# Pairing the x-row loads and rebalancing the key-square loads on the SP queue of the Flamingo block kernel

A Trainium2 kernel in raw Bass, reviewed for correctness before it was run.

## The reference

~~~python
import numpy as np
import jax
import jax.numpy as jnp
def _softmax(x, axis=-1):
    return jax.nn.softmax(x, axis=axis)
def _gelu(x):
    return jax.nn.gelu(x, approximate=True)
def _silu(x):
    return jax.nn.silu(x)
def _sigmoid(x):
    return jax.nn.sigmoid(x)
def _layernorm(x, axis=-1, eps=1e-05):
    m = jnp.mean(x, axis=axis, keepdims=True)
    v = jnp.var(x, axis=axis, keepdims=True)
    return (x - m) / jnp.sqrt(v + eps)
def _scatter_add(tgt, idx, src, axis=0):
    return tgt.at[idx].add(src)
def _segment_sum(src, seg, n):
    return jax.ops.segment_sum(src, seg, n)
kernel_name = 'mk_flamingo_gated_d1_seqx_r4_fa5512'
def setup_inputs(seed: int=0):
    np.random.seed(seed)
    _w = jnp.asarray
    def _rec_inputs():
        import jax
        import jax.numpy as jnp
        _rk = jax.random.key(seed)
        x = -0.0003929 + 0.9999 * jax.random.normal(jax.random.fold_in(_rk, 1), (64, 256, 256), jnp.float32)
        _lenS = 256 - jax.random.randint(jax.random.fold_in(_rk, 7), (64,), 0, max(1, 256 // 4) + 1, jnp.int32)
        _lenS2 = 77 - jax.random.randint(jax.random.fold_in(_rk, 8), (64,), 0, max(1, 77 // 4) + 1, jnp.int32)
        _ctx_1024P = jax.random.normal(jax.random.fold_in(_rk, 11), (64, 16, 256), jnp.float32)
        _ctx_1024c = jax.random.dirichlet(jax.random.fold_in(_rk, 511), 0.3 * jnp.ones((16,), jnp.float32), (64, 77))
        _ctx_1024t = jnp.einsum('bsk,bkd->bsd', _ctx_1024c, _ctx_1024P)
        _ctx_1024t = _ctx_1024t * jax.lax.rsqrt(jnp.mean(jnp.square(_ctx_1024t)) + 1e-12) * 0.953939
        ctx_1024 = 2.81802e-05 + 1.00001 * (_ctx_1024t + 0.3 * jax.random.normal(jax.random.fold_in(_rk, 611), (64, 77, 256), jnp.float32))
        _validS = jnp.arange(256)[None, :] < _lenS[:, None]
        _validS2 = jnp.arange(77)[None, :] < _lenS2[:, None]
        _causal = jnp.tril(jnp.ones((256, 256), dtype=bool))
        mask_BxSxS2_ik0 = jnp.where(jnp.broadcast_to(_validS2[:, None, :], (64, 256, 77)), 0, 1).astype(jnp.int32)
        _g = jax.random.normal(jax.random.fold_in(_rk, 9001), (2, 1), jnp.float32)
        _g = jnp.sign(_g) * jnp.maximum(jnp.abs(_g), 1.0) + (_g == 0) * 1.0
        g_xattn = _g[0]
        g_ffn = _g[1]
        return (x, ctx_1024, mask_BxSxS2_ik0, g_xattn, g_ffn)
    x, ctx_1024, mask_BxSxS2_ik0, g_xattn, g_ffn = _rec_inputs()
    def _L0_xattn_setup():
        import jax, jax.numpy as jnp
        import numpy as np
        NEG = -1000000000.0
        key = jax.random.key(seed)
        k1, k2, k3, k4 = jax.random.split(key, 4)
        B, Sq, Sk, D = (8, 512, 512, 256)
        query = jax.random.normal(k1, (B, Sq, D), dtype=jnp.float32)
        memories = jax.random.normal(k2, (B, Sk, D), dtype=jnp.float32)
        mask = jax.random.randint(k3, (B, Sq, Sk), 0, 2).astype(jnp.int32)
        W = jax.random.normal(k4, (D, D), dtype=jnp.float32) * (1.0 / np.sqrt(D))
        b = jnp.zeros((D,), dtype=jnp.float32)
        return {'query': query, 'memories': memories, 'mask': mask, 'W': W, 'b': b}
    _L0_xattn_all = _L0_xattn_setup()
    _L0_xattn_in = {k: v for k, v in _L0_xattn_all.items() if k in ('W', 'b')}
    del _L0_xattn_all
    def _L0_ffn_setup():
        import jax, jax.numpy as jnp
        import numpy as np
        key = jax.random.key(seed)
        kx, kw = jax.random.split(key)
        x = jax.random.normal(kx, (32, 1024, 256), dtype=jnp.float32)
        weight = jax.random.normal(kw, (256, 256), dtype=jnp.float32) * 0.01
        return {'x': x, 'weight': weight}
    _L0_ffn_all = _L0_ffn_setup()
    _L0_ffn_in = {k: v for k, v in _L0_ffn_all.items() if k in ('weight',)}
    del _L0_ffn_all
    return {'x': x, 'ctx_1024': ctx_1024, 'mask_BxSxS2_ik0': mask_BxSxS2_ik0, 'g_xattn': g_xattn, 'g_ffn': g_ffn, 'L0_xattn_W': _L0_xattn_in['W'], 'L0_xattn_b': _L0_xattn_in['b'], 'L0_ffn_weight': _L0_ffn_in['weight']}
def reference(x, ctx_1024, mask_BxSxS2_ik0, g_xattn, g_ffn, L0_xattn_W, L0_xattn_b, L0_ffn_weight):
    import jax
    import jax.numpy as jnp
    def _L0_xattn_ref(query, memories, mask, W, b):
        import jax, jax.numpy as jnp
        import numpy as np
        NEG = -1000000000.0
        q = jnp.einsum('bsd,od->bso', query, W) + b
        add_mask = (1.0 - mask.astype(q.dtype)) * NEG
        attn_logits = jnp.einsum('bqd,bkd->bqk', q, memories) + add_mask
        attn_weights = jax.nn.softmax(attn_logits, axis=-1)
        attn_outputs = jnp.einsum('bqk,bkd->bqd', attn_weights, memories)
        return attn_outputs
    def _L0_ffn_ref(x, weight):
        import jax, jax.numpy as jnp
        import numpy as np
        b_weight = jnp.sign(weight)
        return jnp.einsum('bsi,oi->bso', x, b_weight)
    x = x + jnp.tanh(g_xattn[0]) * _L0_xattn_ref(_layernorm(x, axis=-1), ctx_1024, mask_BxSxS2_ik0, L0_xattn_W, L0_xattn_b)
    x = x + jnp.tanh(g_ffn[0]) * _L0_ffn_ref(_layernorm(x, axis=-1), L0_ffn_weight)
    return x
_drawn_inputs = setup_inputs
def setup_inputs(seed=0):
    import zlib
    import numpy as np
    out = dict(_drawn_inputs(seed))
    spreads = {'L0_xattn_b': (0.0, 0.1)}
    factors = {}
    for name, (base, spread) in spreads.items():
        noise = np.random.default_rng([zlib.crc32(name.encode()), seed]).standard_normal(out[name].shape)
        drawn = base * np.exp(spread * noise) if base else spread * noise
        out[name] = jnp.asarray(drawn.astype(out[name].dtype))
    for name, factor in factors.items():
        out[name] = (out[name] * factor).astype(out[name].dtype)
    return out
~~~

## The kernel before

This version failed with a data race:

~~~text
RaceCondition: Single-core race (core 0)
WRITE(ctx_sq) without proper synchronization with prior op READ(ctx_sq) which is DVE instruction #58, but this WRITE is only synchronized with DVE instructions through #54. The current op is SDMA packets on HWDGE queue of SP (qSPDynamicHW) engines 0,1,2,3,4,5,6,7,8,9,10,11,12,13,14,15 (#31 on engine 0).
Prior Instruction I-1654 : DVE StreamTranspose out=[dt.float32@ctx_t_set+320:[[640, 128], [32, 5], [160, 2], [1, 32]]] in=[dt.float32@ctx_sq_set+320:[[640, 128], [64, 5], [1, 2], [2, 32]]]  update:S[keys_done]+=2
Current Instruction I-91 :  SP DMACopy out=[dt.float32@ctx_sq_set+320:[[640, 32], [64, 5], [1, 64]]] in=[dt.float32@in_ctx_1024_dram_set+197120:[[256, 32], [8192, 5], [1, 64]]] queue=qSPDynamicHW mode=Copy oob_is_err=True cce_op=AluOpType.bypass single_packet=False ant_dge_precooked=True  update:S[sq_loaded1]+=16
~~~

~~~python
from contextlib import ExitStack
import concourse.bass as bass
from concourse import mybir
F32 = mybir.dt.float32
F32R = mybir.dt.float32r
I32 = mybir.dt.int32
ALU = mybir.AluOpType
ACT = mybir.ActivationFunctionType
AX = mybir.AxisListType
P = 128
B = 32
N = 8
R = 4
AHEAD = 5
EPS = 1e-5
ROOT = 16.0
NEG = -1e9
DMA = 16
def flamingo_block(nc: bass.Bass, x: bass.AP, ctx: bass.AP, mask: bass.AP, g_xattn: bass.AP,
                   g_ffn: bass.AP, w_q: bass.AP, b_q: bass.AP, w_ffn: bass.AP, out: bass.AP):
    NB, S, D = x.shape
    K = ctx.shape[1]
    T = S // P
    C = D // P
    assert ROOT * ROOT == D and T == 2 and C == 2 and K <= P and NB % N == 0 and 2 * C * K <= 512 and T * D <= 512
    x_rows = x.rearrange("b (p j) d -> b p j d", j=T)
    out_rows = out.rearrange("b (p j) d -> b p j d", j=T)
    mask_pairs = mask.rearrange("b (p j) k -> p b j k", j=T)
    ctx_keys = ctx.rearrange("b k d -> k b d")
    G = P // B
    H = -(-2 * K // B)
    ctx_cols = ctx.rearrange("b k (i e) -> i (b k) e", i=G)
    wq_rows = w_q.rearrange("(p c) i -> p c i", c=C)
    with ExitStack() as stack:
        def sb(name, shape, dt=F32):
            return stack.enter_context(nc.sbuf_tensor(name, shape, dt))
        def ps(name, shape):
            return stack.enter_context(nc.psum_tensor(name, shape, F32))
        def sem(name):
            return stack.enter_context(nc.semaphore(name))
        ident = sb("ident", [P, P])
        ident_r = sb("ident_r", [P, P], F32R)
        wq_raw = sb("wq_raw", [P, C, D])
        wq_c = sb("wq_c", [P, C, D])
        wf_raw = sb("wf_raw", [P, C, D])
        wf_neg = sb("wf_neg", [P, C, D])
        wf_sign = sb("wf_sign", [P, C, D])
        wf_c = sb("wf_c", [P, C, D])
        wf_t = sb("wf_t", [P, C, D], F32R)
        row_sum = sb("row_sum", [P, 2 * C])
        row_mean = sb("row_mean", [P, 2 * C])
        bq_col = sb("bq_col", [P, C])
        g_raw = sb("g_raw", [P, 2])
        g_tanh = sb("g_tanh", [P, 2])
        gate_ffn = sb("gate_ffn", [P, T])
        minus_half = sb("minus_half", [P, 2, T])
        eps = sb("eps", [P, 2, T])
        one = sb("one", [P, T])
        first_exp = sb("first_exp", [P, T])
        wq_copy = sb("wq_copy", [P, D])
        x_in = sb("x_in", [P, N, T, D])
        mask_in = sb("mask_in", [P, N, T, K], I32)
        ctx_v = sb("ctx_v", [K, N, D])
        ctx_sq = sb("ctx_sq", [P, 2, H, B, C])
        ctx_t = sb("ctx_t", [P, 2, C, H * B])
        m_sb = sb("m_sb", [P, C, R, K])
        xs = sb("xs", [P, R, T, D])
        xs_r = sb("xs_r", [P, 2, T, D], F32R)
        x_t = sb("x_t", [P, 2, C, S])
        neg_mask = sb("neg_mask", [P, 2, T, K])
        neg_l = sb("neg_l", [P, 2, T, K])
        neg_max = sb("neg_max", [P, R, T])
        prob = sb("prob", [P, 2, T, K])
        prob_sum = sb("prob_sum", [P, R, T])
        recip = sb("recip", [P, R, T])
        p_t = sb("p_t", [K, 2, S])
        x1 = sb("x1", [P, R, T, D])
        x1_hi = sb("x1_hi", [P, 2, C, S], F32R)
        x1_lo = sb("x1_lo", [P, 2, C, S], F32R)
        st = sb("st", [P, R, 2, T, 3])
        ve = sb("ve", [P, R, 2, T])
        rstd = sb("rstd", [P, R, 2, T])
        mr1 = sb("mr1", [P, R, T])
        shift1 = sb("shift1", [P, R, T])
        c2 = sb("c2", [P, R, T])
        ffn_scaled = sb("ffn_scaled", [P, 2, D])
        y = sb("y", [P, R, T, D])
        xt_ps = ps("xt_ps", [P, C, S])
        ctx_ps = ps("ctx_ps", [P, 512])
        l_ps = ps("l_ps", [P, 512])
        pt_ps = ps("pt_ps", [P, 512])
        pv_ps = ps("pv_ps", [P, T, D])
        x1t_ps = ps("x1t_ps", [P, C, S])
        ffn_ps = [ps(f"ffn_ps{j}", [P, 512]) for j in range(T)]
        wq_loaded = sem("wq_loaded")
        bq_loaded = sem("bq_loaded")
        gates_loaded = sem("gates_loaded")
        wf_loaded = sem("wf_loaded")
        ident_ready = sem("ident_ready")
        half_ready = sem("half_ready")
        ident_r_ready = sem("ident_r_ready")
        gate_ready = sem("gate_ready")
        tanh_ready = sem("tanh_ready")
        prep_step = sem("prep_step")
        wq_mean_done = sem("wq_mean_done")
        wq_sum_done = sem("wq_sum_done")
        wq_ready = sem("wq_ready")
        wf_ready = sem("wf_ready")
        wft_psum = sem("wft_psum")
        wft_ready = sem("wft_ready")
        x_loaded = [sem(f"x_loaded{r}") for r in range(N)]
        mask_loaded = [sem(f"mask_loaded{h}") for h in range(N // 2)]
        ctx_loaded = [sem(f"ctx_loaded{h}") for h in range(N // 2)]
        y_stored = [sem(f"y_stored{r}") for r in range(R)]
        stats1_done = sem("stats1_done")
        ve_done = sem("ve_done")
        rstd_done = sem("rstd_done")
        mr1_done = sem("mr1_done")
        shift1_done = sem("shift1_done")
        xs0_done = sem("xs0_done")
        xs1_done = sem("xs1_done")
        xs_moved = [sem(f"xs_moved{i}") for i in range(2)]
        negmask_done = sem("negmask_done")
        xt_psum = sem("xt_psum")
        xt_done = sem("xt_done")
        xt_half_done = sem("xt_half_done")
        l_psum = sem("l_psum")
        logits_done = sem("logits_done")
        exp_done = sem("exp_done")
        pt_psum = sem("pt_psum")
        pt_done = sem("pt_done")
        recip_done = sem("recip_done")
        pv_psum = sem("pv_psum")
        x1_done = sem("x1_done")
        stats2_done = sem("stats2_done")
        c2_done = sem("c2_done")
        x1t_psum = sem("x1t_psum")
        hi_done = sem("hi_done")
        lo_done = sem("lo_done")
        ffn_psum = sem("ffn_psum")
        ffn_scaled_done = sem("ffn_scaled_done")
        y_done = sem("y_done")
        y_last_done = sem("y_last_done")
        sq_loaded = [sem(f"sq_loaded{h}") for h in range(2)]
        keys_psum = sem("keys_psum")
        keys_done = sem("keys_done")
        m_psum = sem("m_psum")
        m_done = sem("m_done")
        def at_least(eng, s, value):
            if not isinstance(value, int) or value > 0:
                eng.wait_ge(s, value)
        def landed(t0, n, ring=N):
            return t0 * (DMA // ring) + DMA * (n // ring + 1)
        def squares(t0, n):
            return not isinstance(t0, int) or 6 <= t0 + n < NB - 2
        def sq_landed(t0, n):
            return t0 * (G * DMA // 4) + G * DMA * (n // 4 - (n % 4 == 0))
        def norm1_at(n):
            return (n - 3) % R
        def norm2_at(n):
            return (n + 2) % R
        def moves(t0, n):
            return not isinstance(t0, int) or MOVE_FIRST <= t0 + n < MOVE_END
        def moved(t0, n):
            return t0 * (DMA // 2) + DMA * ((n - MOVE_FIRST) // 2 + 1)
        def exists(t0, n):
            return not isinstance(t0, int) or 0 <= t0 + n < NB
        FIRST = N
        LAST = NB - N
        END = NB + 3
        MOVE_FIRST = 6
        MOVE_END = NB - 4
        def pipeline(eng, slot, begin=0):
            for t in range(begin, FIRST):
                slot(t - t % N, t % N)
            with eng.Fori(FIRST // N, LAST // N) as group:
                for r in range(N):
                    slot(group * N, r)
            for t in range(LAST, END):
                slot(t - t % N, t % N)
        block = stack.enter_context(nc.Block())
        @block.sync
        def _(sp):
            def load_x(t0, n):
                sp.dma_start(x_in[:, n % N], x_rows[t0 + n]).then_inc(x_loaded[n % N], DMA)
            def load_mask(t0, n):
                i = n % N
                sp.dma_start(mask_in[:, i:i + 2],
                             mask_pairs[:, bass.ds(t0 + n, 2)]).then_inc(mask_loaded[i // 2], DMA)
            def load_ctx(t0, n):
                i = n % N
                sp.dma_start(ctx_v[:, i:i + 2],
                             ctx_keys[:, bass.ds(t0 + n, 2)]).then_inc(ctx_loaded[i // 2], DMA)
            def load_squares(t0, n, groups):
                h = n // 2 % 2
                for i in groups:
                    keys = ctx_cols[i][bass.ds((t0 + n) * K, H * B)].rearrange("(h s) e -> s h e", s=B)
                    sp.dma_start(ctx_sq[i * B:(i + 1) * B, h].rearrange("p h r c -> p h (r c)"),
                                 keys).then_inc(sq_loaded[h], DMA)
            def move_xs(t0, n):
                i = n % 2
                sp.wait_ge(xs0_done, t0 + n + 1)
                sp.wait_ge(xs1_done, t0 + n + 1)
                sp.dma_start(xs_r[:, i].bitcast(F32), xs[:, n % R]).then_inc(xs_moved[i], DMA)
            load_x(0, 0)
            load_ctx(0, 0)
            load_x(0, 1)
            load_x(0, 2)
            load_mask(0, 0)
            load_ctx(0, 2)
            load_x(0, 3)
            sp.dma_start(wf_raw[:], w_ffn.rearrange("(c p) i -> p c i", c=C)).then_inc(wf_loaded, DMA)
            load_x(0, 4)
            load_mask(0, 2)
            def slot(t0, r):
                t = t0 + r
                if moves(t0, r + 2):
                    move_xs(t0, r + 2)
                if exists(t0, r + AHEAD):
                    at_least(sp, x1_done, t - 2)
                    load_x(t0, r + AHEAD)
                if r % 2 == 0 and exists(t0, r + 4):
                    at_least(sp, pv_psum, t - 2)
                    at_least(sp, negmask_done, t - 2)
                    load_ctx(t0, r + 4)
                    load_mask(t0, r + 4)
                if r % 2 == 0 and exists(t0, r + 6) and squares(t0, r + 6):
                    at_least(sp, keys_done, t + 4 if not isinstance(t, int) or t > 4 else 0)
                    load_squares(t0, r + 6, range(1))
                if r % 2 == 1 and exists(t0, r + 5) and squares(t0, r + 5):
                    load_squares(t0, r + 5, range(1, G))
                if exists(t0, r - 3):
                    i = (r - 3) % R
                    sp.wait_ge(y_done, t - 2)
                    sp.wait_ge(y_last_done, t - 2)
                    sp.dma_start(out_rows[t - 3], y[:, i]).then_inc(y_stored[i], DMA)
            pipeline(sp, slot)
            for i in range(R):
                sp.wait_ge(y_stored[i], DMA * (NB // R))
        @block.gpsimd
        def _(pool):
            pool.memset(ident[:], 0.0).then_inc(ident_ready, 1)
            pool.memset(one[:], 1.0 / ROOT).then_inc(half_ready, 1)
            pool.memset(minus_half[:], -0.5).then_inc(half_ready, 1)
            pool.memset(eps[:], D * EPS).then_inc(half_ready, 1)
            pool.wait_ge(ident_ready, 1)
            pool.affine_select(out=ident[:], in_=ident[:], compare_op=ALU.not_equal, fill=1.0, base=0,
                               pattern=[[-1, P]], channel_multiplier=1).then_inc(ident_ready, 1)
            pool.wait_ge(half_ready, 3)
            def add_eps(i, kinds):
                pool.tensor_tensor(ve[:, i, kinds], st[:, i, kinds, :, 2], eps[:, kinds], ALU.add).then_inc(ve_done, 1)
            def power(i, kinds, k):
                pool.wait_ge(ve_done, k)
                pool.tensor_tensor(rstd[:, i, kinds], ve[:, i, kinds], minus_half[:, kinds],
                                   ALU.pow).then_inc(rstd_done, 1)
            def shift(n):
                i = norm1_at(n)
                pool.tensor_tensor(mr1[:, n % R], st[:, i, 0, :, 1], rstd[:, i, 0], ALU.mult).then_inc(mr1_done, 1)
            def shift_end(n, k):
                pool.wait_ge(mr1_done, k)
                pool.tensor_tensor(shift1[:, n % R], one[:], mr1[:, n % R], ALU.subtract).then_inc(shift1_done, 1)
            def negmask(n):
                pool.tensor_scalar(neg_mask[:, n % 2], mask_in[:, n % N], -1.0, NEG, ALU.add,
                                   ALU.mult).then_inc(negmask_done, 1)
            def norm1(n):
                pool.wait_ge(stats1_done, n + 1)
                add_eps(norm1_at(n), slice(0, 1))
                power(norm1_at(n), slice(0, 1), n + 1)
            def norm1_scaled(n):
                norm1(n)
                pool.wait_ge(rstd_done, n + 1)
                shift(n)
                shift_end(n, n - 1)
            norm1(0)
            norm1(1)
            pool.wait_ge(mask_loaded[0], DMA)
            negmask(0)
            negmask(1)
            norm1_scaled(2)
            norm1_scaled(3)
            pool.wait_ge(mask_loaded[1], DMA)
            pool.wait_ge(logits_done, 1)
            negmask(2)
            norm1_scaled(4)
            def last_sum(t0, n):
                i = n % R
                pool.wait_ge(ffn_scaled_done, t0 + n + 1)
                if exists(t0, n - R):
                    pool.wait_ge(y_stored[i], landed(t0, n - R, R))
                pool.tensor_tensor(y[:, i, T - 1], ffn_scaled[:, n % 2], x1[:, i, T - 1],
                                   ALU.add).then_inc(y_last_done, 1)
            def mask_there(t0, n):
                pool.wait_ge(mask_loaded[n % N // 2], landed(t0, n))
                pool.wait_ge(logits_done, t0 + n - 1)
            def slot(t0, r):
                t = t0 + r
                kinds = slice(0 if exists(t0, r + 3) else 1, 2 if exists(t0, r - 2) else 1)
                late = isinstance(t, int) and t == 2
                if late:
                    mask_there(t0, r + 1)
                    negmask(r + 1)
                    pool.wait_ge(gate_ready, 2)
                if exists(t0, r + 3):
                    pool.wait_ge(stats1_done, t + 4)
                if exists(t0, r - 2):
                    pool.wait_ge(stats2_done, t - 1)
                if kinds.start < kinds.stop:
                    add_eps(r % R, kinds)
                    power(r % R, kinds, t + 4)
                    pool.wait_ge(rstd_done, t + 4)
                if exists(t0, r + 3):
                    shift(r + 3)
                if exists(t0, r - 2):
                    pool.tensor_tensor(c2[:, (r - 2) % R], rstd[:, r % R, 1], gate_ffn[:],
                                       ALU.mult).then_inc(c2_done, 1)
                if exists(t0, r + 3):
                    shift_end(r + 3, t + 2)
                if exists(t0, r + 1) and not late:
                    mask_there(t0, r + 1)
                if exists(t0, r - 3):
                    last_sum(t0, r - 3)
                if exists(t0, r + 1) and not late:
                    negmask(r + 1)
            pipeline(pool, slot, 2)
        @block.scalar
        def _(act):
            def scale_rows(t0, n):
                act.wait_ge(shift1_done, t0 + n - 1)
                act.wait_ge(x_loaded[n % N], landed(t0, n))
                at_least(act, xt_psum, t0 + n - 3)
                for j, done in enumerate((xs0_done, xs1_done)):
                    act.activation(xs[:, n % R, j], x_in[:, n % N, j], ACT.Identity,
                                   scale=rstd[:, norm1_at(n), 0, j:j + 1],
                                   bias=shift1[:, n % R, j:j + 1]).then_inc(done, 1)
            def keys_step(pair, count):
                act.wait_ge(keys_psum, count)
                act.activation(ctx_t[:, pair, :, 0:2 * K], ctx_ps[:, 0:C * 2 * K].rearrange("p (c k) -> p c k", c=C),
                               ACT.Copy).then_inc(keys_done, 2)
            def m_step(c, pair, count, psum=ctx_ps):
                act.wait_ge(m_psum, count)
                act.activation(m_sb[:, c, 2 * pair:2 * pair + 2],
                               psum[:, 0:2 * K].rearrange("p (b k) -> p b k", b=2),
                               ACT.Copy, scale=-ROOT).then_inc(m_done, 1)
            def transposed_half(n):
                act.wait_ge(xt_psum, n + 1)
                act.activation(x_t[:, n, 0], xt_ps[:, 0], ACT.Identity, bias=one[:, 0:1]).then_inc(xt_done, 1)
            act.dma_start(wq_raw[:], wq_rows).then_inc(wq_loaded, DMA)
            act.dma_start(bq_col[:], b_q.rearrange("(p c) -> p c", c=C)).then_inc(bq_loaded, DMA)
            act.wait_ge(half_ready, 3)
            act.activation(first_exp[:], one[:], ACT.Exp)
            act.dma_start(g_raw[:, 0:1], g_xattn.partition_broadcast(P)).then_inc(gates_loaded, DMA)
            act.dma_start(g_raw[:, 1:2], g_ffn.partition_broadcast(P)).then_inc(gates_loaded, DMA)
            act.wait_ge(wq_loaded, DMA)
            act.activation(wq_copy[:], wq_raw[:, 1], ACT.Copy,
                           accum_out=row_sum[:, 1:2]).then_inc(wq_sum_done, 1)
            keys_step(0, 1)
            act.wait_ge(wq_mean_done, C)
            act.activation(wq_c[:, 1], wq_raw[:, 1], ACT.Identity, bias=row_mean[:, 1:2]).then_inc(wq_ready, 1)
            m_step(0, 0, 1)
            m_step(1, 0, 2, pt_ps)
            transposed_half(0)
            def exps(t0, n):
                act.wait_ge(logits_done, t0 + n + 1)
                at_least(act, pt_psum, t0 + n - 1)
                for j in range(T):
                    ins = act.activation(prob[:, n % 2, j], neg_l[:, n % 2, j], ACT.Exp, scale=-1.0,
                                         bias=neg_max[:, n % R, j:j + 1],
                                         accum_out=prob_sum[:, n % R, j:j + 1])
                ins.then_inc(exp_done, 1)
            def transposed_p(t0, n):
                act.wait_ge(pt_psum, t0 + n + 1)
                at_least(act, pv_psum, t0 + n - 1)
                act.activation(p_t[:, n % 2], pt_ps[0:K, 0:S], ACT.Copy,
                               scale=g_tanh[0:K, 0:1]).then_inc(pt_done, 1)
            def transposed_x(t0, n):
                act.wait_ge(xt_psum, t0 + n + 1)
                at_least(act, l_psum, t0 + n - 1)
                act.activation(x_t[:, n % 2], xt_ps[:], ACT.Copy).then_inc(xt_done, 1)
            def scaled_ffn(t0, n):
                act.wait_ge(c2_done, t0 + n + 1)
                act.wait_ge(ffn_psum, t0 + n + 1)
                at_least(act, y_last_done, t0 + n - 1)
                act.activation(ffn_scaled[:, n % 2], ffn_ps[T - 1][:, 0:D], ACT.Copy,
                               scale=c2[:, n % R, T - 1:T]).then_inc(ffn_scaled_done, 1)
            def high(t0, n):
                act.wait_ge(x1t_psum, t0 + n + 1)
                at_least(act, ffn_psum, t0 + n - 1)
                act.activation(x1_hi[:, n % 2], x1t_ps[:], ACT.Copy).then_inc(hi_done, 1)
            transposed_half(1)
            exps(0, 0)
            keys_step(1, 2)
            act.wait_ge(gates_loaded, 2 * DMA)
            act.activation(g_tanh[:], g_raw[:], ACT.Tanh).then_inc(tanh_ready, 1)
            scale_rows(0, 2)
            act.wait_ge(tanh_ready, 1)
            transposed_p(0, 0)
            transposed_x(0, 2)
            exps(0, 1)
            m_step(0, 1, 3)
            m_step(1, 1, 4, ffn_ps[1])
            scale_rows(0, 3)
            def slot(t0, r):
                t = t0 + r
                second = isinstance(t, int) and t == 2
                third = isinstance(t, int) and t == 3
                if exists(t0, r - 1):
                    transposed_p(t0, r - 1)
                if second:
                    high(t0, 0)
                    act.wait_ge(wft_psum, 1)
                    for i in range(C):
                        ins = act.activation(wf_t[:, i], ffn_ps[i][:, 0:D], ACT.Copy)
                    ins.then_inc(wft_ready, 1)
                if r % 2 == 0 and exists(t0, r + 2) and not squares(t0, r + 2):
                    keys_step((r // 2 + 1) % 2, 3 if t < 4 else 4)
                if second:
                    scale_rows(t0, 4)
                if exists(t0, r + 1):
                    transposed_x(t0, r + 1)
                if third:
                    high(t0, 1)
                if exists(t0, r - 3):
                    scaled_ffn(t0, r - 3)
                if exists(t0, r - 2) and not second and not third:
                    high(t0, r - 2)
                if third:
                    scale_rows(t0, 5)
                if exists(t0, r):
                    exps(t0, r)
                if r % 2 == 0 and exists(t0, r + 2):
                    m_step(0, (r // 2 + 1) % 2, t + 3)
                if r % 2 == 1 and exists(t0, r + 1):
                    m_step(1, (r // 2 + 1) % 2, t + 3)
                if exists(t0, r + 3) and not second:
                    scale_rows(t0, r + 3)
            pipeline(act, slot, 2)
        @block.vector
        def _(dve):
            def moments(src, i, k, kind, done):
                dve.bn_stats(st[:, k, kind].rearrange("p j s -> p (j s)"),
                             src[:, i].rearrange("p j d -> p d j")).then_inc(done, 1)
            def stats1(t0, n):
                dve.wait_ge(x_loaded[n % N], landed(t0, n))
                at_least(dve, mr1_done, t0 + n - 5)
                moments(x_in, n % N, norm1_at(n), 0, stats1_done)
            step = [0]
            def prepared(ins):
                step[0] += 1
                ins.then_inc(prep_step, 1)
                return step[0]
            def scale_rows(n):
                i = norm1_at(n)
                dve.wait_ge(rstd_done, n + 1)
                for j, done in enumerate((xs0_done, xs1_done)):
                    dve.tensor_scalar(xs[:, n, j], x_in[:, n, j], st[:, i, 0, j:j + 1, 1],
                                      rstd[:, i, 0, j:j + 1], ALU.subtract, ALU.mult).then_inc(done, 1)
            def transposed_half(n):
                dve.wait_ge(xt_psum, n + 1)
                dve.tensor_scalar(x_t[:, n, 1], ffn_ps[0][:, 0:S], 1.0 / ROOT, None, ALU.add).then_inc(xt_half_done, 1)
            stats1(0, 0)
            dve.wait_ge(ident_ready, 2)
            dve.tensor_copy(ident_r[:], ident[:]).then_inc(ident_r_ready, 1)
            dve.wait_ge(wq_loaded, DMA)
            dve.wait_ge(prep_step, prepared(dve.tensor_reduce(row_sum[:, 0:1], wq_raw[:, 0], AX.X, ALU.add)))
            dve.wait_ge(bq_loaded, DMA)
            dve.wait_ge(wq_sum_done, 1)
            for c in range(C):
                dve.tensor_scalar(row_mean[:, c:c + 1], row_sum[:, c:c + 1], bq_col[:, c:c + 1], -1.0 / D,
                                  ALU.subtract, ALU.mult).then_inc(wq_mean_done, 1)
            dve.wait_ge(wq_mean_done, C)
            dve.tensor_scalar(wq_c[:, 0], wq_raw[:, 0], row_mean[:, 0:1], None, ALU.add).then_inc(wq_ready, 1)
            stats1(0, 1)
            scale_rows(0)
            transposed_half(0)
            scale_rows(1)
            stats1(0, 2)
            def signs():
                dve.wait_ge(wf_loaded, DMA)
                dve.wait_ge(prep_step, prepared(dve.tensor_scalar(wf_neg[:], wf_raw[:], 0.0, None, ALU.is_lt)))
                return prepared(dve.scalar_tensor_tensor(out=wf_sign[:], in0=wf_raw[:], scalar=0.0, in1=wf_neg[:],
                                                         op0=ALU.is_gt, op1=ALU.subtract))
            def sign_sums(k):
                dve.wait_ge(prep_step, k)
                return prepared(dve.tensor_reduce(row_sum[:, C:2 * C], wf_sign[:], AX.X, ALU.add))
            def centred_signs(k):
                dve.wait_ge(prep_step, k)
                dve.wait_ge(prep_step, prepared(dve.tensor_scalar(row_mean[:, C:2 * C], row_sum[:, C:2 * C],
                                                                  1.0 / D, None, ALU.mult)))
                for c in range(C):
                    ins = dve.tensor_scalar(wf_c[:, c], wf_sign[:, c], row_mean[:, C + c:C + c + 1], None,
                                            ALU.subtract)
                ins.then_inc(wf_ready, 1)
                dve.wait_ge(tanh_ready, 1)
                for j in range(T):
                    dve.tensor_scalar(gate_ffn[:, j:j + 1], g_tanh[:, 1:2], ROOT, None, ALU.mult).then_inc(gate_ready, 1)
            def logits_there(t):
                dve.wait_ge(l_psum, t + 1)
                dve.wait_ge(negmask_done, t + 1)
            def prob_recip(t0, n):
                dve.wait_ge(exp_done, t0 + n + 1)
                dve.reciprocal(recip[:, n % R], prob_sum[:, n % R]).then_inc(recip_done, 1)
            def logits(n):
                for j in range(T):
                    ins = dve.tensor_tensor_reduce(out=neg_l[:, n % 2, j], in0=l_ps[:, j * K:(j + 1) * K],
                                                   in1=neg_mask[:, n % 2, j], scale=1.0, scalar=3.0e38,
                                                   op0=ALU.add, op1=ALU.min,
                                                   accum_out=neg_max[:, n % R, j:j + 1])
                ins.then_inc(logits_done, 1)
            def residual1(t0, n):
                i = n % R
                dve.wait_ge(pv_psum, t0 + n + 1)
                dve.wait_ge(recip_done, t0 + n + 1)
                at_least(dve, y_last_done, t0 + n - 3)
                for j in range(T):
                    ins = dve.scalar_tensor_tensor(out=x1[:, i, j], in0=pv_ps[:, j], scalar=recip[:, i, j:j + 1],
                                                   in1=x_in[:, n % N, j], op0=ALU.mult, op1=ALU.add)
                ins.then_inc(x1_done, 1)
            def first_sum(t0, n):
                i = n % R
                dve.wait_ge(ffn_psum, t0 + n + 1)
                dve.wait_ge(c2_done, t0 + n + 1)
                if exists(t0, n - R):
                    dve.wait_ge(y_stored[i], landed(t0, n - R, R))
                dve.scalar_tensor_tensor(out=y[:, i, 0], in0=ffn_ps[0][:, 0:D], scalar=c2[:, i, 0:1], in1=x1[:, i, 0],
                                         op0=ALU.mult, op1=ALU.add).then_inc(y_done, 1)
            def stats2(t0, n):
                dve.wait_ge(x1_done, t0 + n + 1)
                at_least(dve, ve_done, t0 + n + 2)
                moments(x1, n % R, norm2_at(n), 1, stats2_done)
            def low(t0, n):
                dve.wait_ge(hi_done, t0 + n + 1)
                dve.tensor_tensor(x1_lo[:, n % 2], x1t_ps[:], x1_hi[:, n % 2].bitcast(F32),
                                  ALU.subtract).then_inc(lo_done, 1)
            logits_there(0)
            logits(0)
            transposed_half(1)
            stats1(0, 3)
            logits_there(1)
            logits(1)
            signs_step = signs()
            prob_recip(0, 0)
            sums_step = sign_sums(signs_step)
            residual1(0, 0)
            centred_signs(sums_step)
            stats1(0, 4)
            def slot(t0, r):
                t = t0 + r
                late = isinstance(t, int) and t == 2
                if exists(t0, r - 2) and not late:
                    stats2(t0, r - 2)
                if exists(t0, r + 4) and not late:
                    stats1(t0, r + 4)
                if exists(t0, r):
                    logits_there(t)
                if exists(t0, r - 1) and not late:
                    prob_recip(t0, r - 1)
                if exists(t0, r):
                    logits(r)
                if late:
                    stats1(t0, 5)
                if exists(t0, r - 3):
                    first_sum(t0, r - 3)
                if exists(t0, r - 2):
                    low(t0, r - 2)
                if late:
                    stats2(t0, 0)
                    prob_recip(t0, 1)
                if exists(t0, r - 1):
                    residual1(t0, r - 1)
                if late:
                    stats1(t0, 6)
                if r % 2 == 1 and exists(t0, r + 3) and squares(t0, r + 3):
                    h = (r + 3) // 2 % 2
                    dve.wait_ge(sq_loaded[h], sq_landed(t0, r + 3))
                    dve.wait_ge(m_psum, t + 1)
                    dve.transpose(ctx_t[:, h].rearrange("p c (h s) -> p h c s", s=B),
                                  ctx_sq[:, h].rearrange("p h r c -> p h c r")).then_inc(keys_done, 2)
            pipeline(dve, slot, 2)
        @block.tensor
        def _(pe):
            def keys_step(n):
                for c in range(C):
                    for b in range(2):
                        at = (c * 2 + b) * K
                        ins = pe.transpose(ctx_ps[:, at:at + K],
                                           ctx_v[:, n + b].rearrange("k (p c) -> k c p", c=C)[:, c],
                                           ident[0:K, 0:K])
                ins.then_inc(keys_psum, 1)
            def pair_keys(t0, n):
                pe.wait_ge(ctx_loaded[n % N // 2], landed(t0, n))
                pe.wait_ge(m_done, t0 + n)
                keys_step(n % N)
            def m_step(c, pair, keys, count, psum=ctx_ps):
                pe.wait_ge(keys_done, keys)
                if psum is ctx_ps:
                    at_least(pe, m_done, count - 1)
                for o in range(C):
                    ins = pe.matmul(psum[:, 0:2 * K], wq_c[:, o, c * P:(c + 1) * P], ctx_t[:, pair, o, 0:2 * K],
                                    start=(o == 0), stop=(o == C - 1))
                ins.then_inc(m_psum, 1)
            def warm_up(n):
                for _ in range(n):
                    pe.transpose(x1t_ps[:, 0, 0:P], ident[:], ident[:])
            def transpose_halves(n):
                pe.wait_ge(xs0_done, n + 1)
                pe.wait_ge(xs1_done, n + 1)
                for c, half in enumerate((xt_ps[:, 0], ffn_ps[0][:, 0:S])):
                    for j in range(T):
                        ins = pe.transpose(half[:, j * P:(j + 1) * P], xs[:, n, j, c * P:(c + 1) * P], ident[:])
                ins.then_inc(xt_psum, 1)
            def transpose_x(t0, n):
                if moves(t0, n):
                    pe.wait_ge(xs_moved[n % 2], moved(t0, n))
                else:
                    pe.wait_ge(xs0_done, t0 + n + 1)
                    pe.wait_ge(xs1_done, t0 + n + 1)
                at_least(pe, xt_done, t0 + n)
                for c in range(C):
                    for j in range(T):
                        if moves(t0, n):
                            ins = pe.transpose(xt_ps[:, c, j * P:(j + 1) * P].bitcast(F32R),
                                               xs_r[:, n % 2, j, c * P:(c + 1) * P], ident_r[:])
                        else:
                            ins = pe.transpose(xt_ps[:, c, j * P:(j + 1) * P],
                                               xs[:, n % R, j, c * P:(c + 1) * P], ident[:])
                ins.then_inc(xt_psum, 1)
            pe.wait_ge(ident_ready, 2)
            warm_up(16)
            pe.wait_ge(ctx_loaded[0], DMA)
            keys_step(0)
            warm_up(6)
            pe.wait_ge(wq_ready, C)
            m_step(0, 0, 2, 1)
            m_step(1, 0, 2, 2, pt_ps)
            def logits(n):
                for j in range(T):
                    for c in range(C):
                        ins = pe.matmul(l_ps[:, j * K:(j + 1) * K], x_t[:, n, c, j * P:(j + 1) * P],
                                        m_sb[:, c, n], start=(c == 0), stop=(c == C - 1))
                ins.then_inc(l_psum, 1)
            transpose_halves(0)
            warm_up(5)
            pe.wait_ge(ident_r_ready, 1)
            def transpose_p(t0, n):
                pe.wait_ge(exp_done, t0 + n + 1)
                at_least(pe, pt_done, t0 + n)
                for j in range(T):
                    ins = pe.transpose(pt_ps[0:K, j * P:(j + 1) * P], prob[:, n % 2, j], ident[:])
                ins.then_inc(pt_psum, 1)
            def values(t0, n):
                i = n % N
                pe.wait_ge(pt_done, t0 + n + 1)
                pe.wait_ge(ctx_loaded[i // 2], landed(t0, n))
                at_least(pe, x1_done, t0 + n)
                for j in range(T):
                    ins = pe.matmul(pv_ps[:, j], p_t[:, n % 2, j * P:(j + 1) * P], ctx_v[:, i],
                                    start=True, stop=True)
                ins.then_inc(pv_psum, 1)
            pe.wait_ge(xt_done, 1)
            pe.wait_ge(xt_half_done, 1)
            pe.wait_ge(m_done, 2)
            logits(0)
            transpose_halves(1)
            pair_keys(0, 2)
            warm_up(2)
            pe.wait_ge(xt_done, 2)
            pe.wait_ge(xt_half_done, 2)
            pe.wait_ge(logits_done, 1)
            logits(1)
            transpose_p(0, 0)
            warm_up(3)
            transpose_x(0, 2)
            m_step(0, 1, 4, 3)
            values(0, 0)
            m_step(1, 1, 4, 4, ffn_ps[1])
            def slot(t0, r):
                t = t0 + r
                late = isinstance(t, int) and t == 2
                if exists(t0, r + 1) and not late:
                    transpose_x(t0, r + 1)
                if exists(t0, r - 1):
                    transpose_p(t0, r - 1)
                if late:
                    warm_up(2)
                if r % 2 == 0 and exists(t0, r + 2) and not squares(t0, r + 2) and not late:
                    pair_keys(t0, r + 2)
                if exists(t0, r):
                    pe.wait_ge(xt_done, t + 1)
                    if r % 2 == 0:
                        pe.wait_ge(m_done, t + 2)
                    at_least(pe, logits_done, t)
                if exists(t0, r - 2):
                    pe.wait_ge(x1_done, t - 1)
                    at_least(pe, lo_done, t - 2)
                for j in range(T):
                    for c in range(C):
                        last = (j, c) == (T - 1, C - 1)
                        if exists(t0, r):
                            ins = pe.matmul(l_ps[:, j * K:(j + 1) * K],
                                            x_t[:, r % 2, c, j * P:(j + 1) * P], m_sb[:, c, r % R],
                                            start=(c == 0), stop=(c == C - 1))
                            if last:
                                ins.then_inc(l_psum, 1)
                        if exists(t0, r - 2):
                            ins = pe.transpose(x1t_ps[:, c, j * P:(j + 1) * P],
                                               x1[:, (r - 2) % R, j, c * P:(c + 1) * P], ident[:])
                            if last:
                                ins.then_inc(x1t_psum, 1)
                if late:
                    pe.wait_ge(wf_ready, 1)
                    for i in range(C):
                        for o in range(C):
                            ins = pe.transpose(ffn_ps[i][:, o * P:(o + 1) * P], wf_c[:, o, i * P:(i + 1) * P],
                                               ident[:])
                    ins.then_inc(wft_psum, 1)
                    pair_keys(t0, r + 2)
                if exists(t0, r - 1):
                    values(t0, r - 1)
                if late:
                    transpose_x(t0, r + 1)
                if r % 2 == 0 and exists(t0, r + 2):
                    m_step(0, (r // 2 + 1) % 2, t + 4, t + 3)
                if r % 2 == 1 and exists(t0, r + 1):
                    m_step(1, (r // 2 + 1) % 2, t + 3, t + 3)
                if exists(t0, r - 2):
                    pe.wait_ge(hi_done, t - 1)
                    at_least(pe, y_done, t - 2)
                    at_least(pe, ffn_scaled_done, t - 2)
                    if late:
                        pe.wait_ge(wft_ready, 1)
                    for n, part in enumerate((x1_hi, x1_lo)):
                        if n == 1:
                            pe.wait_ge(lo_done, t - 1)
                        for j in range(T):
                            for c in range(C):
                                ins = pe.matmul(ffn_ps[j][:, 0:D], part[:, r % 2, c, j * P:(j + 1) * P],
                                                wf_t[:, c], start=(n == 0 and c == 0),
                                                stop=(n == 1 and c == C - 1))
                    ins.then_inc(ffn_psum, 1)
            pipeline(pe, slot, 2)
_INS = ["x", "ctx_1024", "mask_BxSxS2_ik0", "g_xattn", "g_ffn", "L0_xattn_W", "L0_xattn_b", "L0_ffn_weight"]
def kernel(**inputs):
    import numpy as _np
    import concourse.bacc as _bacc
    from concourse import mybir as _mybir
    from concourse.bass_utils import run_bass_kernel_spmd as _run
    nc = _bacc.Bacc("TRN2", target_bir_lowering=False, num_devices=1)
    arrays, args = {}, []
    for name in _INS:
        a = _np.ascontiguousarray(inputs[name])
        arrays[f"in_{name}_dram"] = a
        args.append(nc.dram_tensor(f"in_{name}_dram", a.shape, _mybir.dt.from_np(a.dtype), kind="ExternalInput").ap())
    out = nc.dram_tensor("out_0_dram", inputs["x"].shape, _mybir.dt.float32, kind="ExternalOutput").ap()
    flamingo_block(nc, *args, out)
    r = _run(nc, [arrays], core_ids=[0])
    return r.results[0]["out_0_dram"]
~~~

## The change

The change cuts the number of DMAs that SP issues per trip. After the first eight rows, two batch rows of `x` are fetched by one DMA (`load_x_pair`), and every second slot issues one. Consumers learn of a row through `rows_there`, which waits on the row's own semaphore for rows 0 to 7 and on the pair's even semaphore afterwards. The four 32-partition key-square loads are split two and two between even and odd slots, so that the issue work is even.

~~~diff
--- before.py
+++ after.py
@@ -23,8 +23,9 @@
     T = S // P
     C = D // P
     assert ROOT * ROOT == D and T == 2 and C == 2 and K <= P and NB % N == 0 and 2 * C * K <= 512 and T * D <= 512
     x_rows = x.rearrange("b (p j) d -> b p j d", j=T)
+    x_rows_pair = x.rearrange("b (p j) d -> p b (j d)", j=T)
     out_rows = out.rearrange("b (p j) d -> b p j d", j=T)
     mask_pairs = mask.rearrange("b (p j) k -> p b j k", j=T)
     ctx_keys = ctx.rearrange("b k d -> k b d")
     G = P // B
@@ -150,8 +151,13 @@
             if not isinstance(value, int) or value > 0:
                 eng.wait_ge(s, value)
         def landed(t0, n, ring=N):
             return t0 * (DMA // ring) + DMA * (n // ring + 1)
+        def rows_there(eng, t0, n):
+            if isinstance(t0, int) and t0 + n < N:
+                eng.wait_ge(x_loaded[n], DMA)
+            else:
+                eng.wait_ge(x_loaded[n % N // 2 * 2], landed(t0, n))
         def squares(t0, n):
             return not isinstance(t0, int) or 6 <= t0 + n < NB - 2
         def sq_landed(t0, n):
             return t0 * (G * DMA // 4) + G * DMA * (n // 4 - (n % 4 == 0))
@@ -182,8 +188,12 @@
         @block.sync
         def _(sp):
             def load_x(t0, n):
                 sp.dma_start(x_in[:, n % N], x_rows[t0 + n]).then_inc(x_loaded[n % N], DMA)
+            def load_x_pair(t0, n):
+                i = n % N
+                sp.dma_start(x_in[:, i:i + 2].rearrange("p b j d -> p b (j d)"),
+                             x_rows_pair[:, bass.ds(t0 + n, 2)]).then_inc(x_loaded[i], DMA)
             def load_mask(t0, n):
                 i = n % N
                 sp.dma_start(mask_in[:, i:i + 2],
                              mask_pairs[:, bass.ds(t0 + n, 2)]).then_inc(mask_loaded[i // 2], DMA)
@@ -215,21 +225,23 @@
             def slot(t0, r):
                 t = t0 + r
                 if moves(t0, r + 2):
                     move_xs(t0, r + 2)
-                if exists(t0, r + AHEAD):
-                    at_least(sp, x1_done, t - 2)
+                if isinstance(t, int) and t + AHEAD < N:
                     load_x(t0, r + AHEAD)
+                elif r % 2 == 1 and exists(t0, r + AHEAD):
+                    at_least(sp, x1_done, t - 1)
+                    load_x_pair(t0, r + AHEAD)
                 if r % 2 == 0 and exists(t0, r + 4):
                     at_least(sp, pv_psum, t - 2)
                     at_least(sp, negmask_done, t - 2)
                     load_ctx(t0, r + 4)
                     load_mask(t0, r + 4)
                 if r % 2 == 0 and exists(t0, r + 6) and squares(t0, r + 6):
                     at_least(sp, keys_done, t + 4 if not isinstance(t, int) or t > 4 else 0)
-                    load_squares(t0, r + 6, range(1))
+                    load_squares(t0, r + 6, range(G // 2))
                 if r % 2 == 1 and exists(t0, r + 5) and squares(t0, r + 5):
-                    load_squares(t0, r + 5, range(1, G))
+                    load_squares(t0, r + 5, range(G // 2, G))
                 if exists(t0, r - 3):
                     i = (r - 3) % R
                     sp.wait_ge(y_done, t - 2)
                     sp.wait_ge(y_last_done, t - 2)
@@ -325,9 +337,9 @@
         @block.scalar
         def _(act):
             def scale_rows(t0, n):
                 act.wait_ge(shift1_done, t0 + n - 1)
-                act.wait_ge(x_loaded[n % N], landed(t0, n))
+                rows_there(act, t0, n)
                 at_least(act, xt_psum, t0 + n - 3)
                 for j, done in enumerate((xs0_done, xs1_done)):
                     act.activation(xs[:, n % R, j], x_in[:, n % N, j], ACT.Identity,
                                    scale=rstd[:, norm1_at(n), 0, j:j + 1],
@@ -439,9 +451,9 @@
             def moments(src, i, k, kind, done):
                 dve.bn_stats(st[:, k, kind].rearrange("p j s -> p (j s)"),
                              src[:, i].rearrange("p j d -> p d j")).then_inc(done, 1)
             def stats1(t0, n):
-                dve.wait_ge(x_loaded[n % N], landed(t0, n))
+                rows_there(dve, t0, n)
                 at_least(dve, mr1_done, t0 + n - 5)
                 moments(x_in, n % N, norm1_at(n), 0, stats1_done)
             step = [0]
             def prepared(ins):
~~~

## The check

The check is the build for the chip, then a run in the instruction-level simulator with its race detector on. The run must end, and the outputs must be finite and agree with the reference within bounds. The ways it can end:

A. it passes
B. a data race: two accesses to the same memory (SBUF, PSUM or DRAM) that nothing orders, a PSUM bank conflict among them
C. a semaphore race: a wait that different increments can meet, or an increment or clear that is not ordered with a wait and can change what the wait sees
D. deadlock or hang: instructions wait on each other for ever, whether the build finds the cycle, the simulator stops, or the run times out
E. NaN or inf turns up in an output or on the way
F. wrong values: finite, but they differ from the reference by more than the check allows
G. a read of memory that was never written or still holds another tile's data, or an access out of bounds
H. the build refuses the kernel: no space, an operand or instruction that the hardware rules do not allow, or a check of the builder such as low-precision accumulation
I. the chip stops the program with an error

## The review, before the run

**Least trusted: reuse of `ctx_sq`, SP against the DVE transpose.**

`ctx_sq` has two halves, chosen by `h = n // 2 % 2`. Pairs 6 and 10 both use h=1.
- Pair 6 is loaded at SP slots 0 and 1. DVE reads it in `dve.transpose` at the end of slot 3 (`r + 3 == 6`).
- Pair 10 begins to overwrite that half at SP slot 4 (`r + 6 == 10`).

The only direct guard is `at_least(sp, keys_done, t + 4 if not isinstance(t, int) or t > 4 else 0)`. At t=4 it evaluates to 0, so no wait is emitted.

The needed value would be 8. `keys_done` reaches 2, 4 and 6 from the ScalarE steps for pairs 0, 2 and 4, and 8 from the transpose of pair 6. That equals `t + 4` at t=4, so the formula is right and its start is one even slot late.

The earlier report matches this place. Source offset 197120 = 770·256, and 770 = 10·77, so the racing write is pair 10, group 0.

**Can another wait cover it after the change?** These are the SP waits up to the slot-4 square load:
- Slot 3, `at_least(sp, x1_done, t - 1)`: value 2, which is `residual1(1)` in DVE slot 2.
- Slot 3 store: `y_done` ≥ 1, which is `first_sum(0)` in DVE slot 3. It is followed by `low(1)`, two `residual1(2)` instructions and then the transpose. Counting back from the transpose at #58 gives #54, the limit in the old report.
- Slot 3 store: `y_last_done` ≥ 1. Pool's chain reaches `stats2(1)` and earlier logits, all before `first_sum(0)`.
- Slot 4 `move_xs(6)`: `xs0_done` and `xs1_done` ≥ 7. ACT slot 3 has by then seen `logits_done` ≥ 4 and `m_psum` ≥ 6. PE's step 6 needs only `keys_done` ≥ 6.
- Slot 4 context load: `pv_psum` ≥ 2 and `negmask_done` ≥ 2, both older.

None passes DVE #54. The paired x load has no wait at slot 4. Its next wait, `x1_done` ≥ 4 at slot 5, would cover groups 2 and 3 of pair 10. Groups 0 and 1 go out at slot 4, so two unguarded DMAs now stand where there was one.

The same gap leaves the `sq_loaded[1]` increments of pair 10 unordered with DVE's wait for 64. The old version had that too, and the data race was reported first.

**x pair loads: safe.**
- Ranges: slots 0–2 load rows 5–7 singly. Slots 3, 5 and 7 load 8/9, 10/11 and 12/13, and the loop at t=9 loads 14/15. No row is skipped or repeated.
- Slot reuse: at odd t the DMA overwrites the buffers of rows t−3 and t−2. `x1_done` ≥ t−1 covers `residual1(t-2)`. `stats1` and the `xs` readers precede it.
- Counts: `x_loaded[0]` is 16 after row 0 and 32 after pair 8/9. `landed(0, 8)` and `landed(0, 9)` are both 32. In the loop `t0 * 2` adds 16 per group of eight.
- Odd semaphores are used only for the first eight rows, as `rows_there` has it.
- Shapes: both sides are [128, 2, 512] fp32, and j and d merge contiguously.

**Liveness: safe.** SP at odd s waits for `residual1(s-2)` in DVE slot s−1. The earliest user of the new pair is `stats1` in DVE slot s+1. The loads and stores needed for slot s−1 were issued before.

**`xs_r` reuse: safe.** `scale_rows(n)` follows `transposed_x(n-2)` on ACT, which waits for PE's transpose of n−2.

**`ctx_t` reuse: safe.** The transpose waits for `m_psum` ≥ t+1 before it writes.

**Square load bounds and numerics: safe.** The 160 rows read per pair exceed the 154 used, but `squares` stops before NB−2. The four increments still total 64. No arithmetic changes.

Chances: A 3, B 90, C 3, D 1, E 0.5, F 1, G 0.5, H 1, I 0.
Forecast: B.

## The result

The version failed with a data race.

~~~text
RaceCondition: Single-core race (core 0)
WRITE(ctx_sq) without proper synchronization with prior op READ(ctx_sq) which is DVE instruction #58, but this WRITE is only synchronized with DVE instructions through #54. The current op is SDMA packets on HWDGE queue of SP (qSPDynamicHW) engines 0,1,2,3,4,5,6,7,8,9,10,11,12,13,14,15 (#30 on engine 0).
Prior Instruction I-1620 : DVE StreamTranspose out=[dt.float32@ctx_t_set+320:[[640, 128], [32, 5], [160, 2], [1, 32]]] in=[dt.float32@ctx_sq_set+320:[[640, 128], [64, 5], [1, 2], [2, 32]]]  update:S[keys_done]+=2
Current Instruction I-89 :  SP DMACopy out=[dt.float32@ctx_sq_set+320:[[640, 32], [64, 5], [1, 64]]] in=[dt.float32@in_ctx_1024_dram_set+197120:[[256, 32], [8192, 5], [1, 64]]] queue=qSPDynamicHW mode=Copy oob_is_err=True cce_op=AluOpType.bypass single_packet=False ant_dge_precooked=True  update:S[sq_loaded1]+=16
~~~

## The repair

A later version passed the same check. Against the failing version:

~~~diff
--- before.py
+++ after.py
@@ -237,7 +237,7 @@
                     load_ctx(t0, r + 4)
                     load_mask(t0, r + 4)
                 if r % 2 == 0 and exists(t0, r + 6) and squares(t0, r + 6):
-                    at_least(sp, keys_done, t + 4 if not isinstance(t, int) or t > 4 else 0)
+                    at_least(sp, keys_done, t + 4 if not isinstance(t, int) or t >= 4 else 0)
                     load_squares(t0, r + 6, range(G // 2))
                 if r % 2 == 1 and exists(t0, r + 5) and squares(t0, r + 5):
                     load_squares(t0, r + 5, range(G // 2, G))
~~~

## Why

**The fault.** `ctx_sq` has two halves, chosen by `h = n // 2 % 2`. Pairs 6 and 10 both use half 1. The only direct guard on refilling a half is this line in the SP slot:

`at_least(sp, keys_done, t + 4 if not isinstance(t, int) or t > 4 else 0)`

`at_least` emits no wait for the value 0. A pair's square loads begin in even slots, for pair t+6, whose half was last used by pair t+2. Slots 0 and 2 fill the halves for the first time (pairs 6 and 8) and need no wait. Slot 4 is the first reuse, and `t > 4` excludes it.

**The value needed.** Each key step adds 2 to `keys_done`. ScalarE handles pairs 0, 2 and 4, giving 2, 4 and 6. The DVE transpose of pair 6 makes it 8. At t = 4, `t + 4` is 8, so the formula was right and only its start was late.

**Reading the message.** The source offset 197120 is 770·256, and 770 is 10·77: pair 10. The destination spans 32 partitions, and the source starts at column 0, so this is group 0. The read before it is the transpose out of half 1, which is pair 6.

DVE runs `first_sum(0)` in slot 3, then `low(1)`, two instructions of `residual1(2)`, then the transpose. If the transpose is #58, `first_sum(0)` is #54. SP's latest knowledge of DVE comes from the slot 3 store, `sp.wait_ge(y_done, t - 2)` with value 1, which is exactly `first_sum(0)`. The other SP waits up to that load reach no later DVE instruction.

In SP program order this load is the 31st DMA, after `move_xs(6)` and the context and mask loads of pair 8. That is #30 if the count starts at zero. In the version before, `load_x(9)` also stood in slot 4, so one more x load preceded group 0 in all. Group 0 was then the 32nd, matching its #31.

**The repair.** `t > 4` becomes `t >= 4`. Among the even slots only t = 4 changes: SP now waits for `keys_done` ≥ 8 before pair 10's first DMA. All reads of half 1 for pair 6 are then complete, and groups 2 and 3 follow in SP order in slot 5. This is a real ordering, so it cures the fault and does not merely silence the check. By the code it also puts pair 10's `sq_loaded[1]` increments after DVE's wait for 64. The later version passed the same check.

**Unrelated lines.** `load_x_pair`, `rows_there` and the `x1_done` waits did not cause the race. The version before reports the same two accesses and the same DVE numbers, and the repair leaves these lines alone. Splitting the square loads as `range(G // 2)` did not cause it either. It did move group 1 of pair 10 into the unguarded slot 4, where the same wait now covers it.

**Not settled.** Only the first race is reported, so no run shows whether group 1 or the `sq_loaded[1]` increments would have been flagged next. No run shows whether the overwrite would have changed an output.

## On a chip

It could do harm: if pair 10's DMA lands before DVE reads pair 6, keys of the wrong batch rows enter `ctx_t` and the logits of rows 6 and 7 are wrong, and nothing in the code would report it. This rests on the code, which has no ordering there, and on the Trainium skill's page "DMA: Bandwidth & Descriptors", where a semaphore wait on the issuing sequencer is what holds a DMA back. How often the timing would allow it on a chip is not run.

## The review in hindsight

The review was right in letter and in place. The deciding step was to evaluate the guard at its boundary: "At t=4 it evaluates to 0, so no wait is emitted", next to the needed value 8. It then closed the alternative by listing every SP wait up to that load and showing that "None passes DVE #54", which is the limit the tool printed again. It also decoded 197120 as pair 10, group 0, so it could see that the change left the reported access unguarded.

One sentence rests partly on the code and not on a run: "The old version had that too, and the data race was reported first". The unordered `sq_loaded[1]` increments follow from the code, but no run printed a semaphore race.

## What to carry to other kernels

When a guard on a reused buffer is skipped for the first trips, compute the first trip that reuses each slot and evaluate the guard exactly there. With two halves, the first two fills have no earlier fill's read to wait for, and the third must be ordered after the read of the first. When a change follows a race report, decode the reported addresses to a trip, and check that the change adds an ordering for that pair of accesses; shifting DMAs to other slots left the same race here.
